# Two-layer graph attention over 4096 nodes with residuals and layer normalisation

A Trainium2 kernel in raw Bass, and a series of changes to it. Each change is traced through the code, then its result is given.

The kernel makes five sweeps over 32 adjacency tiles: two halves of 16 row blocks for the first layer, then a half of 16 blocks and two quarters of 8 for the second. In the first layer the scalar and vector engines build scores in `pair` and the vector engine masks them with the tile in `adj_ring`; in the second both engines scale adjacency tiles into `pair16`. The tensor engine accumulates rows and denominators in the six banks of `acc`, three blocks to a bank, and the vector and scalar engines share the read-out. Pool adds residuals and raises variances to the power -0.5, and the normalised output passes through four slots of `fin` to DRAM. Each engine runs its own program, and hand-placed semaphore counts order every hand-over, while `plan0`, `plan1` and `plan2` place the smaller stages between tiles.

## The inputs

The reference program's inputs, by name, type and shape:

~~~text
x: float32 [4096, 128]
adj: float32 [4096, 4096]
L0_gnn_weight: float32 [128, 128]
L0_gnn_a_l: float32 [128]
L0_gnn_a_r: float32 [128]
L0_gnn_b: float32 [128]
L1_gnn_w: float32 [128, 128]
L1_gnn_w_a: float32 [128, 2]
L1_gnn_a: float32 [4, 1]
~~~

## The kernel

This version passes the check below. Parts that the changes do not touch are left out, as marked.

~~~python
from contextlib import ExitStack
import numpy as np
import concourse.bass as bass
from concourse import mybir
ALU = mybir.AluOpType
ACT = mybir.ActivationFunctionType
F32 = mybir.dt.float32
F16 = mybir.dt.float16
BF16 = mybir.dt.bfloat16
I8 = mybir.dt.int8
I32 = mybir.dt.int32
AX = mybir.AxisListType
P = 128
N = 4096
D = 128
DA = D + 1
DV = D + 2
TILES = N // P
HALF = N // 2
HB = HALF // P
QB = HB // 2
RING = 4
STEP = 2 * RING
TURNS = TILES // RING
AHEAD = 2
BANK = 512
PER_BANK = BANK // DA
BANKS = -(-HB // PER_BANK)
SLOTS = BANKS * PER_BANK
H_GROUPS = -(-TILES // 3)
START = H_GROUPS + 1
GROUP = 4
GROUPS = TILES // GROUP
FIN = 4
A_GROUPS = GROUPS // 2
ACT_SLOT = 2
RESIDENT = TILES // 2
SWEEPS0 = 2
L1 = 2
SLOPE = 0.2
EPS = 1e-5
TINY = 1e-12
# ... lines 43 to 45 left out
EXPONENT = 1 << 23
EXP_MASK = 0x7F800000
V_SCALE = 13
W_WIDTHS = [D + 2, D, D, D, D, P, 2, P, 1]
W_AT = [sum(W_WIDTHS[:k]) for k in range(len(W_WIDTHS) + 1)]
W_COLS = W_AT[-1]
NEG_INF = -1e18
WARM_UP = 12
TE_LOW, TE_HIGH = 47.0, 187.0
class Chain:
    def __init__(self, eng, sem, call, per):
        self.eng, self.sem, self.call, self.per, self.k = eng, sem, call, per, 0
    def inc(self, ins):
        self.k += 1
        ins.then_inc(self.sem, 1)
    def wait(self):
        self.eng.wait_ge(self.sem, self.call * self.per + self.k)
    def step(self, ins):
        self.inc(ins)
        self.wait()
    def end(self):
        assert self.k == self.per, (self.k, self.per)
# ... lines 68 to 82 left out
    def ahead(self, k):
        if self.fixed and self.base + k >= TILES:
            return Tile(self.w + 1, self.base + k - TILES)
        return Tile(self.w, self.base + k, *self.at)
def turns(eng, w, lo, hi, tile, step=RING, before=None):
    with eng.Fori(0, (hi - lo) // step) as i:
        for u in range(step):
            if before and u % RING == 0:
                before(i * (step // RING) + u // RING)
            tile(Tile(w, lo + u, i, step))
def build(nc, adjT, adj, xT, x, weights_d, out):
    with ExitStack() as ctx:
        def sb(name, shape, dt=F32):
            return ctx.enter_context(nc.sbuf_tensor(name, shape, dt))
        def sem(name):
            return ctx.enter_context(nc.semaphore(name))
# ... lines 99 to 102 left out
        V = sb("V", [P, TILES * 2 * DV], F16)
# ... lines 104 to 124 left out
        den = sb("den", [P, SLOTS])
        coef = sb("coef", [P, SLOTS])
        none = sb("none", [P, SLOTS])
        stats = sb("stats", [P, GROUP, 6])
        scratch = sb("scratch", [P, 2])
        mv = [sb(f"mv{k}", [P, GROUP, 2]) for k in range(2)]
        veps = [sb(f"veps{k}", [P, GROUP]) for k in range(2)]
        rstd = [sb(f"rstd{k}", [P, GROUP]) for k in range(2)]
        shift = [sb(f"shift{k}", [P, GROUP]) for k in range(2)]
        t_stats = sb("t_stats", [P, QB, 6])
        t_mv = sb("t_mv", [P, QB, 2])
        t_veps = sb("t_veps", [P, QB])
        t_rstd = sb("t_rstd", [P, QB])
        t_half_neg = sb("t_half_neg", [P, QB])
        half_neg = t_half_neg[:, 0:GROUP]
        x1n = sb("x1n", [P, GROUP, D])
        x1T = sb("x1T", [P, GROUP * P])
        xsum = sb("xsum", [P, GROUPS])
        xtot = sb("xtot", [P, 1])
        hmean = sb("hmean", [P, D])
        k_int = sb("k_int", [P, GROUP], I32)
        u1 = sb("u1", [P, GROUP])
        u2 = sb("u2", [P, GROUP])
        rj = sb("rj", [P, GROUP])
# ... lines 149 to 176 left out
        acc = ctx.enter_context(nc.psum_tensor("acc", [P, BANKS, BANK], F32))
        ps_t = ctx.enter_context(nc.psum_tensor("ps_t", [P, BANK], F32))
        ps_h = ctx.enter_context(nc.psum_tensor("ps_h", [P, BANK], F32))
        small = [ps_t, ps_h]
        def el_bank(c):
            return acc[:, c % BANKS, :]
        def acc_of(block, bank0=0):
            c = block % PER_BANK * DA
            return acc[:, bank0 + block // PER_BANK, c:c + DA]
        def den_of(bank0, lo, hi):
            return acc[:, bank0 + lo:bank0 + hi, 0:PER_BANK * DA].rearrange(
                "p k (s c) -> p k s c", c=DA)[:, :, :, D]
        def by_bank(t, lo, hi):
            return t[:, lo * PER_BANK:hi * PER_BANK].rearrange("p (k s) -> p k s", s=PER_BANK)
        w_in = sem("w_in")
# ... lines 192 to 209 left out
        masked = sem("masked")
        scaled_v = sem("scaled_v")
        scaled_a = sem("scaled_a")
        tile_used = sem("tile_used")
        first_done = sem("first_done")
        coef_done = sem("coef_done")
        freed_v = sem("freed_v")
        freed_a = sem("freed_a")
        y0_added = sem("y0_added")
        own = {k: sem(f"own_{k}")
               for k in ("var", "pow", "parts", "mask", "coef", "stats", "tail", "mean", "k", "far")}
        var_done = sem("var_done")
        rstd_done = sem("rstd_done")
        norm_done = sem("norm_done")
        x1_kept = sem("x1_kept")
        t_done = sem("t_done")
        t_copied = sem("t_copied")
        h_done = sem("h_done")
        u_done = sem("u_done")
        r_done = sem("r_done")
# ... lines 230 to 264 left out
        g_acc = sem("g_acc")
        g_var = sem("g_var")
        g_pow = sem("g_pow")
        g_row = sem("g_row")
        g_stored = sem("g_stored")
        BLOCKS = [HB, HB, HB, QB, QB]
        COL0 = [0, HALF, 0, HALF, HALF + QB * P]
        BANK0 = [0, 0, 0, 0, BANKS // 2]
        NBANKS = [-(-n // PER_BANK) for n in BLOCKS]
        FIRST = [BANKS // 2, BANKS // 2, BANKS // 2, 1, NBANKS[-1]]
        DVE_BANKS = [[0, 1, 2], [0, 1, 2], [0, 2, 4], [0], range(NBANKS[-1])]
        ACT_BANKS = [[k for k in range(n) if k not in d] for n, d in zip(NBANKS, DVE_BANKS)]
        SHARE = len(DVE_BANKS[0]) * PER_BANK
        def read_before(banks, w, bank=None):
            return sum(len(banks[v]) for v in range(w)) + (banks[w].index(bank) + 1 if bank is not None else 0)
        def blocks_of(w, bank):
            return range(bank * PER_BANK, min((bank + 1) * PER_BANK, BLOCKS[w]))
        def obuf_row(w, n):
            return n + (QB if w == L1 + 2 else 0)
        def tiles_used(eng, t):
            if t.w or t.base >= RING:
                eng.wait_ge(tile_used, t.n - RING + 1)
        def slot_free1(eng, t):
            if t.w == L1 and t.base < RING:
                eng.wait_ge(masked, t.n - RING + 1)
            else:
                eng.wait_ge(tile_used, t.n - RING + 1)
        def adj_arrived(eng, t):
            eng.wait_ge(adj_in[t.slot], 16 * (t.turn + 1))
        def scores_by_act(t):
            return t.slot == ACT_SLOT
        def cols_of(w):
            return slice(COL0[w], COL0[w] + BLOCKS[w] * P)
        plan0 = {e: {} for e in ("pe", "act", "dve")}
        plan1 = {e: {} for e in ("pe", "act", "dve")}
        def at(plan, tile, stage, g):
            plan.setdefault(tile, []).append((stage, g))
        for k in range(A_GROUPS):
            b0 = 1 + 6 * k
            at(plan0["dve"], b0 + 1, "variance", k)
            at(plan0["pe"], b0 + 2, "turn", k)
            at(plan0["act"], b0 + 5, "copy_T", k)
            at(plan0["pe"], b0 + 4, "project", k)
            at(plan0["dve"], b0 + 6, "powers", k)
            at(plan0["act"], b0 + 8, "exp_r", k)
            at(plan0["dve"], b0 + 9, "parts", k)
            at(plan0["act"], b0 + 10, "high", k)
            at(plan0["dve"], b0 + 10, "low", k)
            b1, g = 6 * k, A_GROUPS + k
            at(plan1["dve"], b1, "variance", g)
            at(plan1["pe"], b1 + 3, "turn", g)
            at(plan1["act"], b1 + 6, "copy_T", g)
            at(plan1["pe"], b1 + 5, "project", g)
            at(plan1["dve"], b1 + 8, "powers", g)
            at(plan1["act"], b1 + 9, "exp_r", g)
            at(plan1["dve"], b1 + 10, "parts", g)
            at(plan1["act"], b1 + 10, "high", g)
            at(plan1["dve"], b1 + 11, "low", g)
        plan2 = {e: {} for e in ("act", "dve")}
        for k in range(3):
            b2 = 8 + 7 * k
            at(plan2["dve"], b2, "last_y", k)
            at(plan2["dve"], b2 + 2, "last_var", k)
            at(plan2["dve"], b2 + 4, "last_shift", k)
            at(plan2["act"], b2 + 7, "finish", k)
        for p in (plan0["dve"], plan1["dve"], plan2["dve"]):
            for tile in p:
                p[tile].sort(key=lambda s: s[1])
        def rows_out(g):
            return (out.rearrange("(t p) d -> p t d", p=P)[:, g * GROUP:(g + 1) * GROUP, :],
                    fin[:, g % FIN * GROUP:(g % FIN + 1) * GROUP, :])
        def last_rows(g):
            if g < HB // GROUP:
                return obuf[:, g * GROUP:(g + 1) * GROUP, :], g * GROUP
            g -= HB // GROUP
            return obuf[:, g * GROUP:(g + 1) * GROUP, :], g % (QB // GROUP) * GROUP
        block = ctx.enter_context(nc.Block())
        @block.sync
        def _(sp):
            def load_xT(c):
                sp.dma_start(xT_sb[:, c * 1024:(c + 1) * 1024],
                             xT[:, c * 1024:(c + 1) * 1024]).then_inc(xT_in[c], 16)
            def load(t):
                tiles_used(sp, t)
                sp.dma_start(adj_ring[:, t.slot, :],
                             adjT[t.w, bass.ds(t.jt, 1), :, :].rearrange("a p n -> p (a n)"))\
                  .then_inc(adj_in[t.slot], 16)
            sp.dma_start(weights[:, :], weights_d).then_inc(w_in, 16)
            load_xT(0)
            load_xT(1)
# ... lines 355 to 357 left out
            for jt in range(1, RING):
                load(Tile(0, jt))
            sp.dma_start(xs[:, :, :], x.rearrange("(t p) d -> p t d", p=P)).then_inc(x_in, 16)
            turns(sp, 0, RING, TILES, load)
            turns(sp, 1, 0, TILES, load)
            def load_again(t):
                if t.w == L1 and t.base < STEP:
                    sp.wait_ge(tile_used, L1 * TILES - RING + t.again_slot + 1)
                else:
                    sp.wait_ge(scaled_v, (t.w - L1) * RESIDENT + t.half - RING + 1)
                off = COL0[t.w] % HALF
                cols = BLOCKS[t.w] * P
# ... lines 370 to 372 left out
            def even(t):
                if not t.resident:
                    load_again(t)
            for jt in range(STEP):
                even(Tile(L1, jt))
            turns(sp, L1, STEP, TILES, even, STEP)
            turns(sp, L1 + 1, 0, TILES, even, STEP)
            turns(sp, L1 + 2, 0, TILES, even, STEP)
            sp.wait_ge(last_done, 1)
            sp.dma_start(*rows_out(GROUPS - 2)).then_inc(stored[(GROUPS - 2) % FIN], 16)
            for s in range(FIN):
                sp.wait_ge(stored[s], 16 * (GROUPS // FIN))
            sp.wait_ge(flag_done, 2)
            far_nodes = sp.value_load(flag[0:1, 0:1], min_val=0, max_val=N)
            with sp.If(far_nodes > 0):
                with sp.Fori(0, TILES) as t:
                    sp.wait_ge(g_e, t * 3 + 2)
                    sp.dma_start(adj_row, adj.rearrange("(t p) n -> t p n", p=P)[bass.ds(t, 1), :, :]
                                 .rearrange("a p n -> p (a n)")).then_inc(g_adj, 16)
                    sp.wait_ge(g_row, t + 1)
                    sp.dma_start(out.rearrange("(t p) d -> t p d", p=P)[bass.ds(t, 1), :, :]
                                 .rearrange("a p d -> p (a d)"), g_out[:, :]).then_inc(g_stored, 16)
        @block.gpsimd
        def _(pool):
            pool.memset(ones[:, :], 1.0).then_inc(consts, 1)
            pool.memset(zeros[:, :], 0.0).then_inc(consts, 1)
            pool.memset(fe[:, :, :], 1.0).then_inc(consts, 1)
            pool.memset(t_half_neg[:, :], -0.5).then_inc(consts, 1)
            pool.wait_ge(x_in, 16)
            pool.wait_ge(w_in, 16)
            pool.tensor_tensor(xs[:, :, :], xs[:, :, :],
                               bb.unsqueeze(1).to_broadcast([P, TILES, D]), ALU.add).then_inc(xb_done, 1)
            pool.wait_ge(consts, 4)
            pool.wait_ge(xb_done, 1)
            def add_share(w):
                pool.wait_ge(freed_a, read_before(ACT_BANKS, w + 1))
                ys = xs[:, w * HB + SHARE:(w + 1) * HB, :]
                pool.tensor_tensor(ys, ys, read0[:, 0:HB - SHARE, :], ALU.add).then_inc(y0_added, 1)
            def rsqrt(c, k=0):
                c.step(pool.tensor_tensor(rstd[k][:, :], veps[k][:, :], half_neg[:, :], ALU.pow))
            def keep(g):
                pool.wait_ge(norm_done, g + 1)
                pool.tensor_copy(xs[:, g * GROUP:(g + 1) * GROUP, :], x1n[:, :, :]).then_inc(x1_kept, 1)
            for g in range(GROUPS):
                pool.wait_ge(var_done, g + 1)
# ... lines 418 to 421 left out
                for k in range(GROUP):
                    ins = pool.tensor_scalar(x1n[:, k, :], xs[:, g * GROUP + k, :], mv[0][:, k, 0:1],
                                             rstd[0][:, k:k + 1], ALU.subtract, ALU.mult)
                ins.then_inc(norm_done, 1)
                if g % A_GROUPS == 0:
                    add_share(g // A_GROUPS)
                keep(g)
            def add_x1(g):
                w = L1 + (g >= HB // GROUP)
                pool.wait_ge(freed_v, read_before(DVE_BANKS, w + 1))
                pool.wait_ge(freed_a, read_before(ACT_BANKS, w + 1))
                rows = last_rows(g)[0]
                pool.tensor_tensor(rows, rows, xs[:, g * GROUP:(g + 1) * GROUP, :], ALU.add)\
                    .then_inc(x1_added, 1)
            def last_rsqrt(g):
                pool.wait_ge(y_done, g + 1)
                rsqrt(Chain(pool, rstd_done, GROUPS + g, 1), g % 2)
            add_x1(0)
            for g in range(4):
                if g < 3:
                    add_x1(g + 1)
                last_rsqrt(g)
            add_x1(4)
            add_x1(5)
            for g in range(4, GROUPS - 2):
                last_rsqrt(g)
            pool.wait_ge(y_done, GROUPS - 1)
            c = Chain(pool, rstd_done, 2 * GROUPS - 2, 1)
            c.step(pool.tensor_tensor(t_rstd[:, :], t_veps[:, :], t_half_neg[:, :], ALU.pow))
            pool.wait_ge(flag_done, 2)
            far_nodes = pool.value_load(flag[0:1, 0:1], min_val=0, max_val=N)
            with pool.If(far_nodes > 0):
                with pool.Fori(0, TILES) as t:
                    pool.wait_ge(g_var, t + 1)
                    pool.tensor_tensor(rstd[0][:, :], veps[0][:, :], half_neg[:, :], ALU.pow).then_inc(g_pow, 1)
        @block.scalar
        def _(act):
            def copy_el(c):
                act.wait_ge(el_done, c + 1)
                act.activation(elb[c // 4][:, c % 4 * BANK:(c % 4 + 1) * BANK], el_bank(c), ACT.Copy)\
                   .then_inc(el_copied, 1)
            def exp_F(a):
                t0 = 3 * a
                n = min(3, TILES - t0)
                act.wait_ge(elr_copied, a + 1)
                act.activation(Fj[:, t0:t0 + n], elr[:, t0:t0 + n, 1], ACT.Exp, scale=SLOPE).then_inc(F_done, 1)
            def tile0(t):
                s = t.slot
                if scores_by_act(t):
                    if t.w or t.base >= RING:
                        act.wait_ge(masked, t.n - RING + 1)
                    act.activation(pair[:, s, :], elb[t.w], ACT.Relu, bias=elr[:, bass.ds(t.jt, 1), 1])\
                       .then_inc(scored_a, 1)
                    act.wait_ge(scored_a, t.turn + 1)
                else:
                    act.wait_ge(scored_v, t.turn * (RING - 1) + s - (s > ACT_SLOT) + 1)
                ins = act.activation(pair[:, s, :], pair[:, s, :], ACT.Exp, scale=1.0 - SLOPE)
                if t.resident:
# ... lines 480 to 482 left out
                ins.then_inc(exped, 1)
            def read_out(w, parts=(0, 1)):
                if w == 1:
                    act.wait_ge(y0_added, 1)
                if w > L1:
                    act.wait_ge(norm_done, GROUPS + (2 if w == L1 + 1 else 4))
                for bank in ACT_BANKS[w]:
                    if (bank >= FIRST[w]) not in parts:
                        continue
                    act.wait_ge(coef_done, 2 * w + 1 + (bank >= FIRST[w]))
                    for n in blocks_of(w, bank):
                        dst = read0[:, n - SHARE, :] if w < L1 else obuf[:, obuf_row(w, n), :]
                        ins = act.activation(dst, acc_of(n, BANK0[w])[:, 0:D],
                                             ACT.Relu if w >= L1 else ACT.Copy, scale=coef[:, n:n + 1])
                    ins.then_inc(freed_a, 1)
            def copy_T(g):
                act.wait_ge(t_done, g + 1)
                if g:
                    act.wait_ge(h_done, g)
                act.activation(x1T[:, :], ps_t[:, :], ACT.Identity,
                               accum_out=xsum[:, g:g + 1]).then_inc(t_copied, 1)
            def exp_r(g):
                act.wait_ge(u_done, g + 1)
                act.activation(rj[:, :], u2[:, :], ACT.Exp).then_inc(r_done, 1)
            def high(g):
                act.wait_ge(q_done, g + 1)
                for k in range(GROUP):
                    ins = act.activation(V_v[:, g * GROUP + k, 0:D], ps_h[:, k * P:(k + 1) * P],
                                         ACT.Copy, scale=q[:, k:k + 1])
                ins.then_inc(hi_done, 1)
            stages = {"copy_T": copy_T, "exp_r": exp_r, "high": high}
            def scale(t):
                if not t.resident:
                    return
                slot_free1(act, t)
                act.activation(pair16[:, t.slot, 0:BLOCKS[t.w] * P],
                               signs[:, bass.ds(t.half, 1), cols_of(t.w)].rearrange("p a n -> p (a n)"),
                               ACT.Relu, scale=pj_f[:, bass.ds(t.jt, 1)]).then_inc(scaled_a, 1)
            for c in range(4):
                copy_el(c)
# ... lines 523 to 545 left out
            for jt in range(TILES):
                if jt == 3:
                    read_out(1)
                for stage, g in plan1["act"].get(jt, []):
                    stages[stage](g)
                if jt >= HB and jt % GROUP == 0:
                    act.wait_ge(p_done, (jt - HB) // GROUP + 2)
                scale(Tile(L1, jt))
            def finish(g):
                last = g == GROUPS - 1
                to, by = (shift[0], t_rstd[:, GROUP:QB]) if last else (shift[g % 2], rstd[g % 2])
                rows = last_rows(g)[0]
                act.wait_ge(shift_done, g + 1 - last)
                if g >= FIN:
                    act.wait_ge(stored[g % FIN], 16 * (g // FIN))
                for n in range(GROUP):
                    ins = act.activation(fin[:, g % FIN * GROUP + n, :], rows[:, n, :], ACT.Identity,
                                         bias=to[:, n:n + 1], scale=by[:, n:n + 1])
                ins.then_inc(norm_done, 1)
                act.wait_ge(norm_done, GROUPS + g + 1 - last)
                act.dma_start(*rows_out(g)).then_inc(stored[g % FIN], 16)
            for w in (L1 + 1, L1 + 2):
                scale(Tile(w, 1))
                if w == L1 + 1:
                    read_out(w - 1, (0,))
                scale(Tile(w, 3))
                read_out(w - 1, (1,) if w == L1 + 1 else (0, 1))
                for jt in range(RING, TILES):
                    for stage, k in plan2["act"].get(jt, []):
                        finish(k + (w - L1 - 1) * 3)
                    scale(Tile(w, jt))
            act.wait_ge(norm_done, GROUPS + 4)
            act.wait_ge(coef_done, 2 * (L1 + 2) + 1)
            for n in range(QB):
                act.activation(obuf[:, QB + n, :], hmean[:, :], ACT.Copy, scale=none[:, n:n + 1])\
                   .then_inc(means_done, 1)
            finish(GROUPS - 1)
            act.wait_ge(flag_done, 2)
            far_nodes = act.value_load(flag[0:1, 0:1], min_val=0, max_val=N)
            with act.If(far_nodes > 0):
                with act.Fori(0, GROUPS) as g:
                    act.wait_ge(g_t, g + 1)
                    act.activation(x1T[:, :], ps_t[:, :], ACT.Copy).then_inc(g_tc, 1)
                    act.wait_ge(g_f, g + 1)
                    act.activation(fb[:, bass.ds(g * BANK, BANK)], acc[:, 0, :], ACT.Copy).then_inc(g_fc, 1)
                    act.wait_ge(g_h, g + 1)
                    act.activation(hfull[:, bass.ds(g * GROUP, GROUP), :],
                                   acc[:, 1, :].rearrange("p (k d) -> p k d", d=D), ACT.Copy).then_inc(g_hc, 1)
                with act.Fori(0, TILES) as t:
                    act.wait_ge(g_e, t * 3 + 5)
# ... lines 596 to 602 left out
        def _(dve):
# ... lines 604 to 606 left out
            dve.wait_ge(wa_copied, 2)
            dve.wait_ge(consts, 3)
            dve.tensor_scalar(walb[:, :], ones[:, :], w0[:, D:D + 1], None, ALU.mult).then_inc(wa_copied, 1)
            dve.wait_ge(wa_done, 2)
            dve.tensor_copy(wf[:, :], ps_t[:, 16:17]).then_inc(wa_copied, 1)
            def copy_elr(a):
                t0 = 3 * a
                n = min(3, TILES - t0)
                ps = small[a % 2][:, 0:n * (D + 2)].rearrange("p (t c) -> p t c", c=D + 2)
                dve.wait_ge(h0_done, a + 1)
                dve.tensor_copy(elr[:, t0:t0 + n, :], ps[:, :, D:D + 2]).then_inc(elr_copied, 1)
            def weigh_h(a):
                t0 = 3 * a
                n = min(3, TILES - t0)
                ps = small[a % 2][:, 0:n * (D + 2)].rearrange("p (t c) -> p t c", c=D + 2)
                dve.wait_ge(F_done, a + 1)
                dve.tensor_tensor(haug[:, t0:t0 + n, 0:D], ps[:, :, 0:D],
                                  Fj[:, t0:t0 + n].unsqueeze(2).to_broadcast([P, n, D]), ALU.mult)
                dve.tensor_copy(haug[:, t0:t0 + n, D], Fj[:, t0:t0 + n]).then_inc(haug_done, 1)
            def score(t):
                if scores_by_act(t) or t.w == L1:
                    return
                if t.w or t.base >= RING:
                    dve.wait_ge(masked, t.n - RING + 1)
                dve.tensor_scalar(pair[:, t.slot, :], elb[t.w], elr[:, bass.ds(t.jt, 1), 1], 0.0,
                                  ALU.add, ALU.max).then_inc(scored_v, 1)
            def mask(t):
                s = t.slot
                dve.wait_ge(exped, t.n + 1)
                adj_arrived(dve, t)
                dve.scalar_tensor_tensor(out=adj_ring[:, s, :], in0=adj_ring[:, s, :], scalar=0.0,
                                         in1=pair[:, s, :], op0=ALU.not_equal, op1=ALU.mult)\
                   .then_inc(masked, 1)
            def tile0(t):
                score(t.ahead(AHEAD))
                mask(t)
            def factors(w, part):
                lo, hi = (0, FIRST[w]) if part == 0 else (FIRST[w], NBANKS[w])
                c = Chain(dve, own["coef"], 2 * w + part, 3)
                d, fac = by_bank(den, lo, hi), by_bank(coef, lo, hi)
                dens = den_of(BANK0[w], lo, hi)
                if part == 0:
                    if hi < NBANKS[w]:
                        dve.wait_ge(first_done, w + 1)
                    else:
                        dve.wait_ge(tile_used, TILES * (w + 1))
                    if w:
                        dve.wait_ge(freed_a, read_before(ACT_BANKS, w))
                else:
                    dve.wait_ge(tile_used, TILES * (w + 1))
                if w < L1:
                    f = by_bank(fe[:, w, :], lo, hi)
                    c.step(dve.tensor_tensor(d, dens, f, ALU.mult))
                    c.step(dve.tensor_scalar(d, d, TINY, None, ALU.max))
                    c.step(dve.reciprocal(d, d))
                    dve.tensor_tensor(fac, d, f, ALU.mult).then_inc(coef_done, 1)
                else:
                    empty = by_bank(none, lo, hi)
                    c.step(dve.tensor_scalar(empty, dens, 0.0, None, ALU.is_equal))
                    c.step(dve.tensor_tensor(d, dens, empty, ALU.add))
                    c.step(dve.reciprocal(fac, d))
                    dve.memset(scratch[:, 0:1], 0.0).then_inc(coef_done, 1)
                c.end()
            def read_out(w, between=None):
                def read(banks, part):
                    dve.wait_ge(coef_done, 2 * w + 1 + part)
                    for bank in banks:
                        for n in blocks_of(w, bank):
                            rows, factor = acc_of(n, BANK0[w])[:, 0:D], coef[:, n:n + 1]
                            if w < L1:
                                y = xs[:, w * HB + n, :]
                                ins = dve.scalar_tensor_tensor(out=y, in0=rows, scalar=factor, in1=y,
                                                               op0=ALU.mult, op1=ALU.add)
                            else:
                                ins = dve.tensor_scalar(obuf[:, obuf_row(w, n), :], rows, factor, 0.0,
                                                        ALU.mult, ALU.max)
                        ins.then_inc(freed_v, 1)
                early = 2 if w <= L1 else 1
                factors(w, 0)
                if w > L1:
                    dve.wait_ge(norm_done, GROUPS + (2 if w == L1 + 1 else 4))
                read(DVE_BANKS[w][:early], 0)
                if between:
                    between()
                factors(w, 1)
                read(DVE_BANKS[w][early:], 1)
            def moments(c, rows, k=0):
                dve.memset(scratch[:, 0:1], 0.0)
                for n in range(GROUP):
                    ins = dve.bn_stats(stats[:, n, :], rows(n))
                c.step(ins)
                dve.memset(scratch[:, 1:2], 0.0)
                for n in range(GROUP):
                    ins = dve.bn_aggr(mv[k][:, n, :], stats[:, n, :])
                c.step(ins)
# ... lines 702 to 732 left out
            def parts(g):
                c = Chain(dve, own["parts"], g, 2)
                rows = V_v[:, g * GROUP:(g + 1) * GROUP, :]
                dve.wait_ge(r_done, g + 1)
                dve.tensor_tensor(q[:, :], rj[:, :], hinv[:, :].bitcast(F32), ALU.mult).then_inc(q_done, 1)
                dve.wait_ge(q_done, g + 1)
                c.step(dve.tensor_copy(rows[:, :, D], q[:, :]))
                c.step(dve.tensor_tensor(rows[:, :, DV + D], q[:, :], rows[:, :, D], ALU.subtract))
                c.end()
            def low(g):
                dve.wait_ge(hi_done, g + 1)
                for k in range(GROUP):
                    row = V_v[:, g * GROUP + k, :]
                    ins = dve.scalar_tensor_tensor(out=row[:, DV:DV + D], in0=ps_h[:, k * P:(k + 1) * P],
                                                   scalar=q[:, k:k + 1], in1=row[:, 0:D],
                                                   op0=ALU.mult, op1=ALU.subtract)
                ins.then_inc(v_done, 1)
            def mask_powers(call, t0, n):
                c = Chain(dve, own["mask"], call, 2)
                cols = slice(t0, t0 + n)
                c.step(dve.scalar_tensor_tensor(out=te[:, cols], in0=kf[:, cols], scalar=Kb[:, 0:1],
                                                in1=hef[:, cols], op0=ALU.subtract, op1=ALU.add))
                c.step(dve.tensor_scalar(tec[:, cols], te[:, cols], 254.0, 1.0, ALU.min, ALU.max))
                dve.tensor_scalar(pj[:, cols], tec[:, cols], float(EXPONENT), None, ALU.mult)\
                   .then_inc(p_done, 1)
                c.end()
# ... lines 759 to 778 left out
            dve.wait_ge(elr_copied, H_GROUPS)
            turns(dve, 0, START, TILES - RING, tile0, STEP)
            for jt in range(TILES - RING, TILES):
                if jt == TILES - AHEAD:
                    dve.wait_ge(el_copied, N // BANK)
                tile0(Tile(0, jt))
            dve.wait_ge(fe_done, 2)
            dve.wait_ge(xb_done, 1)
            for jt in range(TILES):
                if jt == 1:
                    read_out(0)
                for stage, g in plan0["dve"].get(jt, []):
                    stages[stage](g)
                if jt == 26:
                    dve.wait_ge(u_done, A_GROUPS)
                    dve.tensor_reduce(kpart[:, :], kf[:, 0:HB], AX.X, ALU.max).then_inc(k_part, 1)
                if jt == 30:
                    dve.wait_ge(k_row, 1)
                    dve.tensor_reduce(k1[:, :], ps_t[0:1, 0:P], AX.X, ALU.max).then_inc(k_one, 1)
                tile0(Tile(1, jt))
            c = Chain(dve, own["k"], 0, 1)
# ... lines 800 to 802 left out
            dve.wait_ge(p_done, 1)
            def scale(t):
                if t.resident:
                    return
                slot_free1(dve, t)
                s, cols = t.again_slot, BLOCKS[t.w] * P
                dve.wait_ge(again_in[s], 16 * ((t.w - L1) * (TILES // STEP) + t.again_turn + 1))
                dve.tensor_scalar(pair16[:, t.slot, 0:cols], adj_ring[:, s, 0:cols], 0.0,
                                  pj_f[:, bass.ds(t.jt, 1)], ALU.is_gt, ALU.mult).then_inc(scaled_v, 1)
            scale(Tile(L1, 0))
            scale(Tile(L1, 2))
            read_out(1)
            for jt in range(TILES):
                for stage, g in plan1["dve"].get(jt, []):
                    stages[stage](g)
                if jt >= RING:
                    if jt >= HB and jt % GROUP == 0:
                        dve.wait_ge(p_done, (jt - HB) // GROUP + 2)
                if jt == 28:
                    dve.wait_ge(t_copied, GROUPS)
                    dve.tensor_reduce(xtot[:, :], xsum[:, :], AX.X, ALU.add).then_inc(mean_in, 1)
                    dve.wait_ge(mean_in, 1)
                    dve.tensor_scalar(xmb[:, :], ones[:, :], xtot[:, 0:1], 1.0 / N, ALU.mult, ALU.mult)\
# ... lines 826 to 829 left out
            dve.wait_ge(mean_mm, 1)
            dve.tensor_scalar(hmean[:, :], ps_t[:, 0:P], 0.0, None, ALU.max).then_inc(mean_done, 1)
            dve.wait_ge(mean_done, 1)
            c = Chain(dve, own["far"], 0, 3)
            dve.tensor_scalar(far[:, 0, :], te[:, :], TE_HIGH, None, ALU.is_gt)
            c.step(dve.tensor_scalar(far[:, 1, :], te[:, :], TE_LOW, None, ALU.is_lt))
            c.step(dve.tensor_reduce(far_any[:, :], far[:, :, :], AX.XY, ALU.add))
            dve.sem_inc(far_done, 1)
            def row_of(v, n):
                return v[:, bass.ds(n, 1), :].rearrange("p a d -> p (a d)")
            def last_y(g):
                rows, n0 = last_rows(g)
                c = Chain(dve, own["stats"], g, 1)
                dve.wait_ge(x1_added, g + 1)
                for n in range(GROUP):
                    ins = dve.scalar_tensor_tensor(out=rows[:, n, :], in0=hmean[:, :],
                                                   scalar=none[:, n0 + n:n0 + n + 1],
                                                   in1=rows[:, n, :], op0=ALU.mult, op1=ALU.add)
                c.step(ins)
                dve.memset(scratch[:, 0:1], 0.0)
                for n in range(GROUP):
                    ins = dve.bn_stats(stats[:, n, :], rows[:, n, :])
                ins.then_inc(stats_done, 1)
                c.end()
            def last_var(g):
                c = Chain(dve, own["mean"], g, 1)
                k = g % 2
                dve.wait_ge(stats_done, g + 1)
                if g >= 2:
                    dve.wait_ge(norm_done, GROUPS + g - 1)
                dve.memset(scratch[:, 1:2], 0.0)
                for n in range(GROUP):
                    ins = dve.bn_aggr(mv[k][:, n, :], stats[:, n, :])
                c.step(ins)
                dve.tensor_scalar(veps[k][:, :], mv[k][:, :, 1], EPS, None, ALU.add).then_inc(y_done, 1)
                c.end()
            def last_shift(g):
                k = g % 2
                dve.wait_ge(rstd_done, GROUPS + g + 1)
                dve.scalar_tensor_tensor(out=shift[k][:, :], in0=mv[k][:, :, 0], scalar=-1.0, in1=rstd[k][:, :],
                                         op0=ALU.mult, op1=ALU.mult).then_inc(shift_done, 1)
            stages = {"last_y": last_y, "last_var": last_var, "last_shift": last_shift}
            for w in (L1 + 1, L1 + 2):
                scale(Tile(w, 0))
                read_out(w - 1, lambda: scale(Tile(w, 2)))
                for jt in range(RING, TILES):
                    for stage, k in plan2["dve"].get(jt, []):
                        stages[stage](k + (w - L1 - 1) * 3)
                    scale(Tile(w, jt))
                if w == L1 + 2:
                    dve.wait_ge(far_sum, 1)
                    dve.tensor_copy(flag[:, :], ps_t[0:1, 256:257]).then_inc(flag_done, 1)
            c = Chain(dve, own["tail"], 0, 4)
            factors(L1 + 2, 0)
            rows = obuf[:, QB:HB, :]
            dve.wait_ge(coef_done, 2 * (L1 + 2) + 1)
            for n in range(QB):
                dve.wait_ge(means_done, n + 1)
                ins = dve.scalar_tensor_tensor(out=rows[:, n, :], in0=acc_of(n, BANK0[-1])[:, 0:D],
                                               scalar=coef[:, n:n + 1], in1=rows[:, n, :],
                                               op0=ALU.mult, op1=ALU.max)
            c.step(ins)
            c.step(dve.tensor_tensor(rows, rows, xs[:, TILES - QB:TILES, :], ALU.add))
            dve.memset(scratch[:, 0:1], 0.0)
            for n in range(QB):
                ins = dve.bn_stats(t_stats[:, n, :], rows[:, n, :])
            c.step(ins)
            dve.memset(scratch[:, 1:2], 0.0)
            for n in range(QB):
                ins = dve.bn_aggr(t_mv[:, n, :], t_stats[:, n, :])
            c.step(ins)
            dve.tensor_scalar(t_veps[:, :], t_mv[:, :, 1], EPS, None, ALU.add).then_inc(y_done, 1)
            c.end()
            dve.wait_ge(rstd_done, 2 * GROUPS - 1)
            dve.scalar_tensor_tensor(out=shift[0][:, :], in0=t_mv[:, GROUP:QB, 0], scalar=-1.0,
                                     in1=t_rstd[:, GROUP:QB], op0=ALU.mult, op1=ALU.mult).then_inc(shift_done, 1)
            dve.wait_ge(stored[(GROUPS - 2) % FIN], 16)
            for n in range(GROUP):
                ins = dve.tensor_scalar(fin[:, (GROUPS - 2) % FIN * GROUP + n, :], rows[:, n, :],
                                        t_mv[:, n, 0:1], t_rstd[:, n:n + 1], ALU.subtract, ALU.mult)
            ins.then_inc(last_done, 1)
            dve.wait_ge(flag_done, 1)
            for s in range(FIN):
                dve.wait_ge(stored[s], 16 * (GROUPS // FIN))
            dve.sem_inc(flag_done, 1)
            far_nodes = dve.value_load(flag[0:1, 0:1], min_val=0, max_val=N)
            with dve.If(far_nodes > 0):
                dve.tensor_scalar(wfb[:, :], ones[:, :], wf[:, 0:1], None, ALU.mult).then_inc(g_w, 1)
                dve.tensor_copy(x1n[:, :, :], xs[:, 0:GROUP, :]).then_inc(g_x, 1)
                with dve.Fori(0, GROUPS - 1) as g:
                    dve.wait_ge(g_hc, g + 1)
                    dve.tensor_copy(x1n[:, :, :], xs[:, bass.ds(g * GROUP + GROUP, GROUP), :]).then_inc(g_x, 1)
                dve.wait_ge(g_hc, GROUPS)
                dve.memset(scratch[:, :], 0.0).then_inc(g_e, 1)
                dve.wait_ge(g_e, 1)
                dve.memset(scratch[:, :], 0.0).then_inc(g_e, 1)
                dve.sem_inc(g_stored, 16)
                with dve.Fori(0, TILES) as t:
# ... lines 928 to 931 left out
                    c.step(dve.tensor_scalar(t_row, adj_row, 0.0, NEG_INF, ALU.is_le, ALU.mult))
                    dve.tensor_tensor(e_row, e_row, t_row, ALU.add).then_inc(g_e, 1)
                    dve.wait_ge(g_e, t * 3 + 3)
                    dve.tensor_reduce(g_max[:, :], e_row, AX.X, ALU.max, negate=True).then_inc(g_e, 1)
                    dve.wait_ge(g_e, t * 3 + 4)
                    dve.memset(scratch[:, 0:1], 0.0).then_inc(g_e, 1)
                    dve.wait_ge(g_exp, t + 1)
                    dve.wait_ge(g_acc, t + 1)
# ... lines 940 to 963 left out
            def el_rows(c):
                if c >= BANKS:
                    pe.wait_ge(el_copied, c - BANKS + 1)
                pe.matmul(el_bank(c), walb[:, :], xT_sb[:, c * BANK:(c + 1) * BANK],
                          start=True, stop=True).then_inc(el_done, 1)
# ... lines 969 to 991 left out
            def clear(bank):
                pe.matmul(acc[:, bank, 0:PER_BANK * DA], zeros[:, 0:P], zeros[:, :], start=True, stop=False,
                          skip_group_check=True)
            def bank_ready(w, bank):
                if w == 0:
                    pe.wait_ge(el_copied, N // BANK)
                else:
                    last = min(w, SWEEPS0 + 1) - 1
                    sem_, banks = (freed_v, DVE_BANKS) if bank in DVE_BANKS[last] else (freed_a, ACT_BANKS)
                    pe.wait_ge(sem_, read_before(banks, last, bank))
# ... lines 1002 to 1013 left out
            def turn(g):
                pe.wait_ge(norm_done, g + 1)
                if g:
                    pe.wait_ge(u_done, g)
                if g == A_GROUPS:
                    pe.wait_ge(p_done, 1)
                for k in range(GROUP):
                    ins = pe.transpose(ps_t[:, k * P:(k + 1) * P], x1n[:, k, :], ident)
                ins.then_inc(t_done, 1)
# ... lines 1023 to 1121 left out
def kernel(x, adj, L0_gnn_weight, L0_gnn_a_l, L0_gnn_a_r, L0_gnn_b, L1_gnn_w, L1_gnn_w_a, L1_gnn_a):
# ... lines 1123 to 1139 left out
    args = [nc.dram_tensor(k, v.shape, mybir.dt.from_np(v.dtype), kind="ExternalInput").ap()
            for k, v in arrays.items()]
    out = nc.dram_tensor("rows_out", (N, D), F32, kind="ExternalOutput").ap()
# ... lines 1143 to 1146 left out
~~~

## The check

Each version is built for the chip and then run in the instruction-level simulator with its race detector on. The run must end, and the outputs must be finite and agree with the reference within bounds. A version can fail by a data race (a PSUM bank conflict among them), a semaphore race, a deadlock, NaN or inf, wrong values, a read of memory that it has not written, or a refusal by the build. The simulator fills memory that was never written with NaN and refuses most reads of bytes that still belong to an earlier tile.

## Change 1, to the kernel above

~~~diff
--- before.py
+++ after.py
@@ -307,7 +307,7 @@
             at(plan0["pe"], b0 + 4, "project", k)
             at(plan0["dve"], b0 + 6, "powers", k)
             at(plan0["act"], b0 + 8, "exp_r", k)
-            at(plan0["dve"], b0 + 9, "parts", k)
+            at(plan0["dve"], b0 + 8, "parts", k)
             at(plan0["act"], b0 + 10, "high", k)
             at(plan0["dve"], b0 + 10, "low", k)
             b1, g = 6 * k, A_GROUPS + k
@@ -379,7 +379,7 @@
             turns(sp, L1 + 1, 0, TILES, even, STEP)
             turns(sp, L1 + 2, 0, TILES, even, STEP)
             sp.wait_ge(last_done, 1)
-            sp.dma_start(*rows_out(GROUPS - 2)).then_inc(stored[(GROUPS - 2) % FIN], 16)
+            sp.dma_start(*rows_out(GROUPS - 1)).then_inc(stored[(GROUPS - 1) % FIN], 16)
             for s in range(FIN):
                 sp.wait_ge(stored[s], 16 * (GROUPS // FIN))
             sp.wait_ge(flag_done, 2)
@@ -785,7 +785,7 @@
             dve.wait_ge(fe_done, 2)
             dve.wait_ge(xb_done, 1)
             for jt in range(TILES):
-                if jt == 1:
+                if jt == 0:
                     read_out(0)
                 for stage, g in plan0["dve"].get(jt, []):
                     stages[stage](g)
~~~

The change runs `parts` one tile earlier in `plan0`, calls `read_out(0)` at `jt == 0`, and makes the sync engine's final store name group `GROUPS - 1`. Two things are to be checked: whether `read_out(0)` waits only on work that needs no sweep-1 mask, and whether that store sends the `fin` rows behind `last_done` and every `stored[s]` reaches `16 * (GROUPS // FIN)`.

`read_out(0)` calls `factors(0, 0)`, which waits for `first_done` at 1, and `factors(0, 1)`, which waits for `tile_used` at `TILES * (w + 1)` = 32. Its `coef_done` waits, at 1 and 2, are fed by those same two calls. Count 32 stands for the tiles of sweep 0, and the vector engine has issued the last of their masks, in `tile0(Tile(0, jt))` for `jt` = 31, before the sweep-1 loop begins. No sweep-1 mask is needed at `jt == 0`.

`last_done` rises when the vector engine has filled `fin` slot `(GROUPS - 2) % FIN` = 2, which is group 6. Group 7 lies in slot 3, written by the scalar engine in `finish(GROUPS - 1)` once `shift_done` is 7. The vector engine raises that seventh count, waits only for `stored[2]` at 16, which is group 2's store, and goes on to `last_done`.

The sync engine, holding `last_done`, now reads slot 3 with nothing ordering it behind the scalar engine's writes: a data race. Behind it stands a second fault. Group 6 is unsent, so `stored[2]` stays at 16 of 32, but that wait follows the racing store.

Verdict: it fails with a data race.

Result: the version failed with a data race.

~~~text
RaceCondition: Single-core race (core 0)
READ(haug) without proper synchronization with prior op WRITE(haug) which is Activation instruction #294, but this READ is only synchronized with Activation instructions through #293. The current op is SDMA packets on HWDGE queue of SP (qSPDynamicHW) engines 0,1,2,3,4,5,6,7,8,9,10,11,12,13,14,15 (#118 on engine 0).
Prior Instruction I-1144 : ACT Activation wait:S[stored3]>=16 out=[dt.float32@haug_set+3612:[[4128, 128], [1, 128]]] in=[dt.float32@haug_set+1548:[[4128, 128], [1, 128]], dt.float32@shift0_set:[[4, 128], [1, 1]], dt.float32@t_rstd_set+4:[[8, 128], [1, 1]], 0] func=ActivationFunctionType.Identity 
[cut]
~~~

## Change 2, to the kernel above

~~~diff
--- before.py
+++ after.py
@@ -271,8 +271,8 @@
         COL0 = [0, HALF, 0, HALF, HALF + QB * P]
         BANK0 = [0, 0, 0, 0, BANKS // 2]
         NBANKS = [-(-n // PER_BANK) for n in BLOCKS]
-        FIRST = [BANKS // 2, BANKS // 2, BANKS // 2, 1, NBANKS[-1]]
-        DVE_BANKS = [[0, 1, 2], [0, 1, 2], [0, 2, 4], [0], range(NBANKS[-1])]
+        FIRST = [BANKS // 2, BANKS // 2, BANKS // 2, 1, 1]
+        DVE_BANKS = [[0, 1, 2], [0, 1, 2], [0, 2, 4], [0], [0]]
         ACT_BANKS = [[k for k in range(n) if k not in d] for n, d in zip(NBANKS, DVE_BANKS)]
         SHARE = len(DVE_BANKS[0]) * PER_BANK
         def read_before(banks, w, bank=None):
@@ -307,7 +307,7 @@
             at(plan0["pe"], b0 + 4, "project", k)
             at(plan0["dve"], b0 + 6, "powers", k)
             at(plan0["act"], b0 + 8, "exp_r", k)
-            at(plan0["dve"], b0 + 9, "parts", k)
+            at(plan0["dve"], b0 + 8, "parts", k)
             at(plan0["act"], b0 + 10, "high", k)
             at(plan0["dve"], b0 + 10, "low", k)
             b1, g = 6 * k, A_GROUPS + k
@@ -322,7 +322,7 @@
             at(plan1["dve"], b1 + 11, "low", g)
         plan2 = {e: {} for e in ("act", "dve")}
         for k in range(3):
-            b2 = 8 + 7 * k
+            b2 = 6 + 8 * k
             at(plan2["dve"], b2, "last_y", k)
             at(plan2["dve"], b2 + 2, "last_var", k)
             at(plan2["dve"], b2 + 4, "last_shift", k)
@@ -785,7 +785,7 @@
             dve.wait_ge(fe_done, 2)
             dve.wait_ge(xb_done, 1)
             for jt in range(TILES):
-                if jt == 1:
+                if jt == 0:
                     read_out(0)
                 for stage, g in plan0["dve"].get(jt, []):
                     stages[stage](g)
~~~

The change sets the last sweep's `FIRST` to 1 and `DVE_BANKS` to `[0]`, moves `parts` and the `plan2` stages, and calls `read_out(0)` at `jt == 0`. Two things are to be checked: whether `factors(L1 + 2, 0)` yields `coef` and `none` for all `QB` blocks the tail reads from finished banks, and whether `read_out(0)` waits only on work needing no sweep-1 mask.

With `FIRST[4]` = 1, `factors(L1 + 2, 0)` takes `lo, hi` = 0, 1: bank 3 of `acc`, since `BANK0[4]` is 3, and slots 0 to 2 of `coef` and `none`. As 1 < `NBANKS[4]` = 3, it waits for `first_done` at 5 instead of `tile_used` at 160. The tail still runs `for n in range(QB)`, three blocks to a bank, so n = 3 reads bank 4. Banks past `FIRST` are covered by part 1's `tile_used` wait, and the tail calls no part 1. From the tensor engine the `means_done` wait brings no more than `first_done` at 5, which the scalar engine learns through `coef_done` and the vector engine has already waited for, and the scalar engine's `slot_free1` count, at most 159 - 4 + 1 = 156.

The matmuls into bank 4 that the tensor engine runs after raising `first_done` are therefore unordered against the vector engine's read. The Trainium skill's PSUM page makes two engines on one bank and quadrant at once a collision. Slots 3 to 7 of `coef` and `none` also still hold sweep 3's values, a fault that only the final comparison would show.

`read_out(0)` at `jt == 0` waits for `first_done` at 1 and `tile_used` at 32, all sweep-0 work whose masks are already issued, so it is sound.

Verdict: it fails with a data race.

Result: the version failed with a data race.

~~~text
PsumBankConflict: PSUM bank conflict (core 0): DVE READ(acc) and the earlier PE WRITE(acc) both use PSUM bank 4, partitions 0-31, and nothing orders them: the earlier instruction is PE instruction #3247 and engine DVE is only synchronized with PE instructions through #3241. Two engines may not access one 2048-byte PSUM bank within the same 32-partition quadrant at the same time, reads included and whether or not their bytes overlap (here partitions 0-127 on PE and 0-127 on DVE): the bank is one single-ported RAM per partition and the hardware does not arbitrate. On trn2 the NEFF runs to completion and NRT reports TRAINIUM_NC_ERROR_TYPE_PSUM_COLLISION (NRT_EXEC_COMPLETED_WITH_ERR, code 1004), a colliding read can return corrupted data and a colliding Activation or DVE write is mostly dropped; measured for every pairing of a PE write, an Activation read or write and a DVE read or write in one block, clean across quadrants and across banks. Order the two with a semaphore wait, or put them on different banks. (neuron-cc's scheduler fences such pairs, in a pass concourse does not run; Tile serializes the accesses to each PSUM bank.)
[cut]
~~~

## Change 3, to the kernel above

~~~diff
--- before.py
+++ after.py
@@ -301,13 +301,13 @@
             plan.setdefault(tile, []).append((stage, g))
         for k in range(A_GROUPS):
             b0 = 1 + 6 * k
-            at(plan0["dve"], b0 + 1, "variance", k)
+            at(plan0["dve"], b0 + 2, "variance", k)
             at(plan0["pe"], b0 + 2, "turn", k)
             at(plan0["act"], b0 + 5, "copy_T", k)
             at(plan0["pe"], b0 + 4, "project", k)
             at(plan0["dve"], b0 + 6, "powers", k)
             at(plan0["act"], b0 + 8, "exp_r", k)
-            at(plan0["dve"], b0 + 9, "parts", k)
+            at(plan0["dve"], b0 + 8, "parts", k)
             at(plan0["act"], b0 + 10, "high", k)
             at(plan0["dve"], b0 + 10, "low", k)
             b1, g = 6 * k, A_GROUPS + k
~~~

The change moves the `variance` stage of `plan0` one tile later, to `b0 + 2`, and its `parts` stage one tile earlier, to `b0 + 8`. Two things are to be checked: whether `norm_done` can rise for `turn` at `b0 + 2` without the vector engine needing that tile's matmuls, and whether `exp_r` can post `r_done` while the vector engine waits in `parts` at `b0 + 8`.

With `b0 = 1 + 6 * k`, `variance` of group k now stands at tile 6k + 3, where `turn` waits for `norm_done` at k + 1. The vector loop runs a tile's stages before `tile0(Tile(1, jt))`, so the last mask before it is that of tile 6k + 2. For k > 0, `parts` of group k - 1 is sorted ahead of `variance` in the same tile; its wait is shown to end below. The adjacency load for that mask waits in `tiles_used` for the tile four earlier, 6k - 2. The vector engine thus reaches `variance` without the matmuls of tile 6k + 3; Pool then passes `var_done`, writes `x1n` and raises `norm_done`. The other wait in `turn`, `u_done` at k, belongs to `powers` of group k - 1 at tile 6k + 1.

`parts` stands at tile 6k + 9 and needs `r_done` from `exp_r`, listed for the same tile. `exp_r` needs `u_done` at k + 1, from `powers` at 6k + 7. Stopped in `parts`, the vector engine has scored through tile 6k + 10, because `score(t.ahead(AHEAD))` runs two ahead, and masked through 6k + 8. The scalar engine's `tile0` needs, through 6k + 9, those scores or, in `ACT_SLOT`, the mask four tiles back, and in a resident tile a load that waits for tile 6k + 5 at most. None of these lies behind `parts`, so both waits end.

Verdict: it passes the check.

Result: the version passed the check.

## Change 4, on top of change 3

~~~diff
--- before.py
+++ after.py
@@ -379,7 +379,7 @@
             turns(sp, L1 + 1, 0, TILES, even, STEP)
             turns(sp, L1 + 2, 0, TILES, even, STEP)
             sp.wait_ge(last_done, 1)
-            sp.dma_start(*rows_out(GROUPS - 2)).then_inc(stored[(GROUPS - 2) % FIN], 16)
+            sp.dma_start(*rows_out(GROUPS - 1)).then_inc(stored[(GROUPS - 1) % FIN], 16)
             for s in range(FIN):
                 sp.wait_ge(stored[s], 16 * (GROUPS // FIN))
             sp.wait_ge(flag_done, 2)
@@ -397,7 +397,7 @@
             pool.memset(ones[:, :], 1.0).then_inc(consts, 1)
             pool.memset(zeros[:, :], 0.0).then_inc(consts, 1)
             pool.memset(fe[:, :, :], 1.0).then_inc(consts, 1)
-            pool.memset(t_half_neg[:, :], -0.5).then_inc(consts, 1)
+            pool.memset(half_neg[:, :], -0.5).then_inc(consts, 1)
             pool.wait_ge(x_in, 16)
             pool.wait_ge(w_in, 16)
             pool.tensor_tensor(xs[:, :, :], xs[:, :, :],
~~~

The change makes the sync engine's final store name group `GROUPS - 1` and has the `-0.5` memset write `half_neg` instead of `t_half_neg`. Two things are to be checked: whether the store and `finish` together send every group, so that each `stored[s]` reaches `16 * (GROUPS // FIN)`, and whether every column of `t_half_neg` that the final `ALU.pow` reads has been written.

`finish` runs for groups 0 to 5 from `plan2` and for group 7 at the end, and each call sends its own rows. The sync engine's store was the sender of group 6, which the vector engine writes to `fin` slot 2 before `last_done`. Naming group 7 leaves `stored[2]` at 16 of 32 and reads slot 3, which the scalar engine writes and `last_done` does not cover. This place is faulty, but the store stands behind `last_done`.

`t_half_neg` has `QB` = 8 columns, and `half_neg` is its columns 0 to 3, so the memset now fills only those four. `rsqrt` reads `half_neg[:, :]`, all written. The final power reads `t_half_neg[:, :]`, all eight, to make `t_rstd` for groups 6 and 7, and columns 4 to 7 got no value from the memset.

That power raises `rstd_done` from 14 to 15, and the vector engine waits for `2 * GROUPS - 1` = 15 before it fills `fin` and raises `last_done`. Pool's read of the four unwritten columns therefore comes before the misdirected store.

Verdict: it reads memory that it has not written, or goes out of bounds.

Result: the version read memory that it had not written, or went out of bounds.

~~~text
RuntimeError: Attempt to read data for sbuf tensor t_half_neg (id: 40) accessed memory that's partially uninitialized
~~~

## Change 5, on top of change 3

~~~diff
--- before.py
+++ after.py
@@ -271,8 +271,8 @@
         COL0 = [0, HALF, 0, HALF, HALF + QB * P]
         BANK0 = [0, 0, 0, 0, BANKS // 2]
         NBANKS = [-(-n // PER_BANK) for n in BLOCKS]
-        FIRST = [BANKS // 2, BANKS // 2, BANKS // 2, 1, NBANKS[-1]]
-        DVE_BANKS = [[0, 1, 2], [0, 1, 2], [0, 2, 4], [0], range(NBANKS[-1])]
+        FIRST = [BANKS // 2, BANKS // 2, BANKS // 2, 1, 1]
+        DVE_BANKS = [[0, 1, 2], [0, 1, 2], [0, 2, 4], [0], [0]]
         ACT_BANKS = [[k for k in range(n) if k not in d] for n, d in zip(NBANKS, DVE_BANKS)]
         SHARE = len(DVE_BANKS[0]) * PER_BANK
         def read_before(banks, w, bank=None):
@@ -301,7 +301,7 @@
             plan.setdefault(tile, []).append((stage, g))
         for k in range(A_GROUPS):
             b0 = 1 + 6 * k
-            at(plan0["dve"], b0 + 2, "variance", k)
+            at(plan0["dve"], b0 + 1, "variance", k)
             at(plan0["pe"], b0 + 2, "turn", k)
             at(plan0["act"], b0 + 5, "copy_T", k)
             at(plan0["pe"], b0 + 4, "project", k)
@@ -574,12 +574,8 @@
                     for stage, k in plan2["act"].get(jt, []):
                         finish(k + (w - L1 - 1) * 3)
                     scale(Tile(w, jt))
-            act.wait_ge(norm_done, GROUPS + 4)
-            act.wait_ge(coef_done, 2 * (L1 + 2) + 1)
-            for n in range(QB):
-                act.activation(obuf[:, QB + n, :], hmean[:, :], ACT.Copy, scale=none[:, n:n + 1])\
-                   .then_inc(means_done, 1)
-            finish(GROUPS - 1)
+            read_out(L1 + 2)
+            finish(GROUPS - 2)
             act.wait_ge(flag_done, 2)
             far_nodes = act.value_load(flag[0:1, 0:1], min_val=0, max_val=N)
             with act.If(far_nodes > 0):
@@ -646,10 +642,7 @@
                 d, fac = by_bank(den, lo, hi), by_bank(coef, lo, hi)
                 dens = den_of(BANK0[w], lo, hi)
                 if part == 0:
-                    if hi < NBANKS[w]:
-                        dve.wait_ge(first_done, w + 1)
-                    else:
-                        dve.wait_ge(tile_used, TILES * (w + 1))
+                    dve.wait_ge(first_done, w + 1)
                     if w:
                         dve.wait_ge(freed_a, read_before(ACT_BANKS, w))
                 else:
@@ -839,8 +832,12 @@
                 return v[:, bass.ds(n, 1), :].rearrange("p a d -> p (a d)")
             def last_y(g):
                 rows, n0 = last_rows(g)
-                c = Chain(dve, own["stats"], g, 1)
-                dve.wait_ge(x1_added, g + 1)
+                if g < GROUPS - 2:
+                    c = Chain(dve, own["stats"], g, 1)
+                    dve.wait_ge(x1_added, g + 1)
+                else:
+                    c = Chain(dve, own["tail"], g - GROUPS + 2, 2)
+                    c.step(dve.tensor_tensor(rows, rows, xs[:, g * GROUP:(g + 1) * GROUP, :], ALU.add))
                 for n in range(GROUP):
                     ins = dve.scalar_tensor_tensor(out=rows[:, n, :], in0=hmean[:, :],
                                                    scalar=none[:, n0 + n:n0 + n + 1],
@@ -879,34 +876,21 @@
                 if w == L1 + 2:
                     dve.wait_ge(far_sum, 1)
                     dve.tensor_copy(flag[:, :], ps_t[0:1, 256:257]).then_inc(flag_done, 1)
-            c = Chain(dve, own["tail"], 0, 4)
-            factors(L1 + 2, 0)
-            rows = obuf[:, QB:HB, :]
-            dve.wait_ge(coef_done, 2 * (L1 + 2) + 1)
-            for n in range(QB):
-                dve.wait_ge(means_done, n + 1)
-                ins = dve.scalar_tensor_tensor(out=rows[:, n, :], in0=acc_of(n, BANK0[-1])[:, 0:D],
-                                               scalar=coef[:, n:n + 1], in1=rows[:, n, :],
-                                               op0=ALU.mult, op1=ALU.max)
-            c.step(ins)
-            c.step(dve.tensor_tensor(rows, rows, xs[:, TILES - QB:TILES, :], ALU.add))
-            dve.memset(scratch[:, 0:1], 0.0)
-            for n in range(QB):
-                ins = dve.bn_stats(t_stats[:, n, :], rows[:, n, :])
-            c.step(ins)
-            dve.memset(scratch[:, 1:2], 0.0)
-            for n in range(QB):
-                ins = dve.bn_aggr(t_mv[:, n, :], t_stats[:, n, :])
-            c.step(ins)
-            dve.tensor_scalar(t_veps[:, :], t_mv[:, :, 1], EPS, None, ALU.add).then_inc(y_done, 1)
-            c.end()
-            dve.wait_ge(rstd_done, 2 * GROUPS - 1)
-            dve.scalar_tensor_tensor(out=shift[0][:, :], in0=t_mv[:, GROUP:QB, 0], scalar=-1.0,
-                                     in1=t_rstd[:, GROUP:QB], op0=ALU.mult, op1=ALU.mult).then_inc(shift_done, 1)
-            dve.wait_ge(stored[(GROUPS - 2) % FIN], 16)
+            read_out(L1 + 2)
+            dve.wait_ge(freed_v, read_before(DVE_BANKS, L1 + 3))
+            dve.wait_ge(freed_a, read_before(ACT_BANKS, L1 + 3) - 1)
+            last_y(GROUPS - 2)
+            last_var(GROUPS - 2)
+            dve.wait_ge(freed_a, read_before(ACT_BANKS, L1 + 3))
+            last_y(GROUPS - 1)
+            last_shift(GROUPS - 2)
+            last_var(GROUPS - 1)
+            g = GROUPS - 1
+            dve.wait_ge(rstd_done, 2 * GROUPS)
+            dve.wait_ge(stored[g % FIN], 16 * (g // FIN))
             for n in range(GROUP):
-                ins = dve.tensor_scalar(fin[:, (GROUPS - 2) % FIN * GROUP + n, :], rows[:, n, :],
-                                        t_mv[:, n, 0:1], t_rstd[:, n:n + 1], ALU.subtract, ALU.mult)
+                ins = dve.tensor_scalar(fin[:, g % FIN * GROUP + n, :], last_rows(g)[0][:, n, :],
+                                        mv[g % 2][:, n, 0:1], rstd[g % 2][:, n:n + 1], ALU.subtract, ALU.mult)
             ins.then_inc(last_done, 1)
             dve.wait_ge(flag_done, 1)
             for s in range(FIN):
~~~

The change splits the last sweep's read-out between the scalar and vector engines, rebuilds the tail from `last_y`, `last_var` and `last_shift`, and moves `variance` to `b0 + 1`. Two things are to be checked: whether Pool fills `rstd` for the last two groups and raises `rstd_done` to `2 * GROUPS`, and whether the store after `last_done` sends the group the vector engine put in `fin`.

On Pool, `for g in range(4, GROUPS - 2)` still ends `last_rsqrt` at group 5, with `rstd_done` at 8 + 6 = 14. Pool then waits for `y_done` at `GROUPS - 1` = 7 and computes `t_rstd` from `t_veps[:, :]`. The diff deletes the vector engine's `dve.tensor_scalar(t_veps[:, :], t_mv[:, :, 1], EPS, None, ALU.add)`, which filled that buffer and raised the seventh `y_done`. The new tail raises the seventh count in `last_var(GROUPS - 2)`, which writes `veps[0]` instead. Pool is released and reads `t_veps` with no value in it.

This read comes before the tail's later faults. `last_shift(GROUPS - 2)` waits for `rstd_done` at 15, the very count that this power posts. The vector engine then wants 16, and Pool's sequence of 14 and one more ends at 15.

After that wait the vector engine would put group 7 in `fin` slot 3, yet the sync engine's store still names `rows_out(GROUPS - 2)`, which `finish(GROUPS - 2)` sends as well. `stored[3]` would stop at 16 of 32. The program is stopped earlier, at Pool's read of unwritten memory.

Verdict: it reads memory that it has not written, or goes out of bounds.

Result: the version read memory that it had not written, or went out of bounds.

~~~text
RuntimeError: Attempt to read data for sbuf tensor t_veps (id: 38) accessed memory that's uninitialized
~~~

## Change 6, to the kernel above

~~~diff
--- before.py
+++ after.py
@@ -302,12 +302,12 @@
         for k in range(A_GROUPS):
             b0 = 1 + 6 * k
             at(plan0["dve"], b0 + 1, "variance", k)
-            at(plan0["pe"], b0 + 2, "turn", k)
+            at(plan0["pe"], b0 + 3, "turn", k)
             at(plan0["act"], b0 + 5, "copy_T", k)
             at(plan0["pe"], b0 + 4, "project", k)
             at(plan0["dve"], b0 + 6, "powers", k)
             at(plan0["act"], b0 + 8, "exp_r", k)
-            at(plan0["dve"], b0 + 9, "parts", k)
+            at(plan0["dve"], b0 + 8, "parts", k)
             at(plan0["act"], b0 + 10, "high", k)
             at(plan0["dve"], b0 + 10, "low", k)
             b1, g = 6 * k, A_GROUPS + k
@@ -322,7 +322,7 @@
             at(plan1["dve"], b1 + 11, "low", g)
         plan2 = {e: {} for e in ("act", "dve")}
         for k in range(3):
-            b2 = 8 + 7 * k
+            b2 = 6 + 8 * k
             at(plan2["dve"], b2, "last_y", k)
             at(plan2["dve"], b2 + 2, "last_var", k)
             at(plan2["dve"], b2 + 4, "last_shift", k)
~~~

The change moves `turn` in `plan0` to `b0 + 3` and `parts` to `b0 + 8`, and respaces the `plan2` stages to `6 + 8 * k`. Two things are to be checked: whether `turn`, `copy_T` and `project` can exchange `t_done` and `t_copied` without a circular wait, and whether `last_y`, `last_var`, `last_shift` and `finish` keep their order on `x1_added`, `rstd_done` and `norm_done`.

For group k, `turn` stands at tile 6k + 4, `project` at 6k + 5 and `copy_T` at 6k + 6. `turn` needs `norm_done` behind `variance` at 6k + 2 and `u_done` behind `powers` at 6k + 1. `copy_T` needs its `t_done` and the `h_done` of group k - 1, projected at 6k - 1. While the tensor engine holds at 6k + 5 for `t_copied`, the scalar engine needs at most a load that waits for tile 6k + 1 and the score of tile 6k + 5, issued in the vector engine's tile 6k + 3. The mask before that, of 6k + 2, needs a load that waits for tile 6k - 2. `parts` of k - 1 at 6k + 3 needs `exp_r` at 6k + 3, fed from 6k + 1. The masks that `turn` follows, through 6k + 4 at most, need exponentials that the scalar engine posts before 6k + 6. No wait leads back.

In `plan2`, `last_y` falls at 6, 14, 22, `last_var` at 8, 16, 24, `last_shift` at 10, 18, 26 and `finish` at 13, 21, 29, all inside 4 to 31. Pool adds group g before its `last_rsqrt`. `last_var` of group 2, at 24, waits for `finish(0)` at 13; group 3, at 8 in the next sweep, waits for `finish(1)` at 21. Groups 4 and 5 likewise follow `finish(2)` at 29 and `finish(3)` at 13.

Verdict: it passes the check.

Result: the version passed the check.
